# A change to a kernel

A Trainium2 kernel in Tile for eight cores. Each change is traced through the code before it is run; then its result is given, and at the end why.

## The inputs

From the reference program:

~~~python
kernel_name = 'mk_audio_tower_d1_tok_audfeat512_r4_f575de'
~~~

The reference program's inputs, by name, type and shape, before any split over the cores:

~~~text
x: bfloat16 [64, 256, 128]
L0_tok_W: bfloat16 [128, 640]
L0_tok_b: bfloat16 [128]
L0_tok_gamma: bfloat16 [128]
L0_tok_beta: bfloat16 [128]
L0_attn_pos_emb: bfloat16 [1, 511, 128]
L0_attn_Wq: bfloat16 [128, 128]
L0_attn_bq: bfloat16 [128]
L0_attn_Wk: bfloat16 [128, 128]
L0_attn_bk: bfloat16 [128]
L0_attn_Wv: bfloat16 [128, 128]
L0_attn_bv: bfloat16 [128]
L0_attn_Wp: bfloat16 [128, 128]
L0_attn_bp: bfloat16 [128]
L0_attn_Wo: bfloat16 [128, 128]
L0_attn_bo: bfloat16 [128]
L0_attn_pos_bias_u: bfloat16 [8, 16]
L0_attn_pos_bias_v: bfloat16 [8, 16]
L0_ffn_Wa: bfloat16 [3, 160, 160]
L0_ffn_ba: bfloat16 [3, 160]
L0_ffn_Ws: bfloat16 [3, 160, 160]
L0_ffn_bs: bfloat16 [3, 160]
~~~

## The kernel

This version passes the check below.

~~~python
import concourse.bass as bass
from concourse import mybir
from concourse.libnrt import (
    PhysicalAddress,
    get_dma_mask_from_physical,
    logical_to_physical_core_id,
)
F32 = mybir.dt.float32
BF16 = mybir.dt.bfloat16
F32R = mybir.dt.float32r
ALU = mybir.AluOpType
ACTF = mybir.ActivationFunctionType
ENG = mybir.EngineType
N_CORES = 8
NB = 8
T = 252
C = 128
H = 8
D = 16
R = 7
M = T // R
P = 511
IH = T // 2
SP2 = IH // 2
MH = M // 2
NEG1X2 = -1.0058441162109375
EPS = 1e-5
ALPHA2 = 3.2 * 3.2
GROUPS = [list(range(N_CORES))]
def input_shard_spec():
    return {"x": (("core_a", "core_b", "hbm"), None, None)}
def _block_mask(nc, t, n, w):
    nc.gpsimd.memset(t, 1.0)
    nc.gpsimd.affine_select(out=t, in_=t, compare_op=ALU.is_ge, fill=0.0, base=0,
                            pattern=[[-w, n]], channel_multiplier=1)
    nc.gpsimd.affine_select(out=t, in_=t, compare_op=ALU.is_ge, fill=0.0, base=w - 1,
                            pattern=[[w, n]], channel_multiplier=-1)
def kernel(tc, ins, outs):
    nc = tc.nc
    out = outs[0]
    x = ins["x"]
    nc.scalar.preload_act_table_set("natural_log_exp_and_others")
    with tc.sbuf_pool(name="const", bufs=1) as cp, tc.sbuf_pool(name="work", bufs=1) as wp:
        xs = wp.tile([128, NB, 2, C], BF16, name="xs")
        for q in range(2):
            nc.sync.dma_start(out=xs[:, 4 * q:4 * q + 4], in_=x[4 * q:4 * q + 4].rearrange("b (p s) c -> p b s c", s=2))
        w_tok = cp.tile([128, 5 * C], BF16, name="w_tok")
        nc.scalar.dma_start(out=w_tok[:], in_=ins["L0_tok_W"][:, :])
        ident = cp.tile([128, 128], BF16, name="ident")
        nc.gpsimd.memset(ident[:], 0.0)
        nc.gpsimd.affine_select(out=ident[:], in_=ident[:], compare_op=ALU.not_equal, fill=1.0, base=0,
                                pattern=[[-1, 128]], channel_multiplier=1)
        warm = cp.tile([128, 512], BF16, name="warm")
        nc.vector.memset(warm[:], 0.0)
        pe_s = cp.tile([128, 4, C], BF16, name="pe_s")
        pos = ins["L0_attn_pos_emb"][0]
        nc.vector.memset(pe_s[96:128, 3], 0.0)
        nc.scalar.dma_start(out=pe_s[:, 0:3], in_=pos[0:384].rearrange("(k p) c -> p k c", p=128))
        nc.scalar.dma_start(out=pe_s[0:127, 3], in_=pos[384:511])
        wts = {}
        for nm in ("Wp", "Wq", "Wk", "Wv", "Wo"):
            t = cp.tile([128, 128], BF16, name="w_" + nm)
            nc.sync.dma_start(out=t[:], in_=ins["L0_attn_" + nm][:, :])
            wts[nm] = t
        vecs = {}
        for nm, key in (("bp", "L0_attn_bp"), ("gamma", "L0_tok_gamma"), ("beta", "L0_tok_beta"), ("bq", "L0_attn_bq"),
                        ("bk", "L0_attn_bk"), ("bv", "L0_attn_bv"), ("bo", "L0_attn_bo")):
            t = cp.tile([128, 1], BF16, name="v_" + nm)
            nc.gpsimd.dma_start(out=t[:], in_=ins[key][:].unsqueeze(1))
            vecs[nm] = t
        for nm, key in (("u", "L0_attn_pos_bias_u"), ("v", "L0_attn_pos_bias_v")):
            t = cp.tile([128, 1], BF16, name="v_" + nm)
            nc.gpsimd.dma_start(out=t[:], in_=ins[key][:, :].flatten().unsqueeze(1))
            vecs[nm] = t
        cen = cp.tile([128, 128], BF16, name="cen")
        nc.vector.tensor_scalar(cen[:], ident[:], -1.0 / C, None, ALU.add)
        onesm = cp.tile([128, 32], BF16, name="onesm")
        nc.vector.memset(onesm[:], 1.0 / C)
        epst = cp.tile([128, 1], F32, name="epst")
        nc.vector.memset(epst[:], EPS)
        hmask = cp.tile([128, H], F32, name="hmask")
        _block_mask(nc, hmask[:], H, D)
        pmask = cp.tile([128, 2], F32, name="pmask")
        nc.vector.tensor_reduce(pmask[:], hmask[:].rearrange("p (t e) -> p e t", e=2), axis=mybir.AxisListType.X, op=ALU.add)
        self_ = cp.tile([128, 4, 128], F32, name="sel")
        nc.gpsimd.memset(self_[:], 0.0)
        nc.gpsimd.affine_select(out=self_[:], in_=self_[:], compare_op=ALU.not_equal, fill=1.0, base=0,
                                pattern=[[-32, 4], [0, 128]], channel_multiplier=1)
        sel = cp.tile([128, 4, 128], F32R, name="selr")
        nc.gpsimd.tensor_copy(sel[:], self_[:])
        xT = wp.tile([128, NB, 256], BF16, name="xT")
        hT = wp.tile([128, NB, 256], BF16, name="hT")
        zT = wp.tile([128, NB, 256], BF16, name="zT")
        nc.gpsimd.memset(hT[:, :, T:256], 0.0)
        nc.gpsimd.memset(zT[:, :, T:256], 0.0)
        qt = wp.tile([128, H, R, M, NB], BF16, name="qt")
        prep = cp.tile([128, H, 512], BF16, name="prep")
        nc.gpsimd.memset(prep[96:128].rearrange("p h x -> p (h x)").bitcast(F32), NEG1X2)
        for h in range(2):
            nc.vector.memset(qt[:, h], 0.0)
        vaug = wp.tile([128, 2, NB, H, D + 1], BF16, name="vaug")
        nc.any.memset(vaug[:, 1, :, :, D], 0.0)
        nc.any.memset(vaug[:, 0, :, :, D], 1.0)
        nc.any.memset(vaug[0:124, 1, :, :, D], 1.0)
        pts = [[wp.tile([128, 4, NB, 128], BF16, name=f"pt{k}{jb}") for jb in range(2)] for k in range(2)]
        for k in range(2):
            for jb in range(2):
                nc.any.memset(pts[k][jb][:, :, :, IH:128], 1.0)
        qv = wp.tile([128, R, M, NB], BF16, name="qv")
        kX = wp.tile([128, 2, 4, 256], BF16, name="kX")
        qX = wp.tile([128, 2, 2, 4, T], BF16, name="qX")
        w3 = {}
        for nm in ("Wq", "Wk"):
            w3[nm] = cp.tile([128, H, 48], BF16, name="w3" + nm)
            nc.gpsimd.memset(w3[nm][:], 0.0)
            nc.gpsimd.tensor_copy(w3[nm][:, :, 16:32], wts[nm][:].rearrange("c (h d) -> c h d", h=H))
        bqu = cp.tile([128, 1], F32, name="bqu")
        bqv = cp.tile([128, 1], F32, name="bqv")
        nc.vector.tensor_tensor(bqu[:], vecs["bq"][:], vecs["u"][:], ALU.add)
        nc.vector.tensor_tensor(bqv[:], vecs["bq"][:], vecs["v"][:], ALU.add)
        eye16 = cp.tile([128, D], F32, name="eye16")
        nc.vector.tensor_reduce(eye16[:], ident[:].rearrange("p (h d) -> p d h", h=H), axis=mybir.AxisListType.X, op=ALU.add)
        hm4 = cp.tile([128, 4], F32, name="hm4")
        nc.vector.tensor_tensor(hm4[:], hmask[:, 0:4], hmask[:, 4:8], ALU.add)
        em2 = cp.tile([128, 2], F32, name="em2")
        nc.vector.tensor_reduce(em2[:], hmask[:].rearrange("p (e t) -> p e t", e=2), axis=mybir.AxisListType.X, op=ALU.add)
        gsel = cp.tile([128, 4, 2, D], F32, name="gsel")
        for t in range(4):
            nc.vector.tensor_scalar(gsel[:, t], eye16[:].unsqueeze(1).to_broadcast([128, 2, D]), hm4[:, t:t + 1], None, ALU.mult)
        brhs = cp.tile([128, 2, 2], F32, name="brhs")
        nc.vector.tensor_scalar(brhs[:, 0], em2[:], bqu[:], None, ALU.mult)
        nc.vector.tensor_scalar(brhs[:, 1], em2[:], vecs["bk"][:], None, ALU.mult)
        bS = cp.tile([128, 3, 2], F32, name="bS")
        ngam = cp.tile([128, 1], F32, name="ngam")
        nc.vector.tensor_scalar(ngam[:], vecs["gamma"][:], -1.0, None, ALU.mult)
        stg = cp.tile([128, 8, 3], F32, name="stg")
        with tc.psum_pool(name="ps1", bufs=4) as pp:
            wps = pp.tile([128, 512], F32, name="cv3", bufs=1)
            for k in range(5):
                nc.tensor.matmul(wps[:], warm[:, 0:128], warm[:], start=True, stop=True)
            wT = cp.tile([128, 5, C], BF16, name="wT")
            def x_half(g):
                tx = pp.tile([128, 8, C], BF16, name="tx", tag="mm")
                ty = pp.tile([128, 8, C], BF16, name="ty", tag="mm")
                for b in range(4):
                    for s in range(2):
                        nc.tensor.transpose((tx if b < 2 else ty)[:, 2 * (b % 2) + s], xs[:, 4 * g + b, s], ident[:])
                for k, (t, eng) in enumerate(((tx, nc.vector.tensor_copy), (ty, nc.scalar.copy))):
                    dst = xT[:, 4 * g + 2 * k:4 * g + 2 * k + 2].rearrange("c b (p s) -> c b s p", s=2)
                    eng(dst, t[:, 0:4].rearrange("c (b s) p -> c b s p", s=2))
            x_half(0)
            tw = pp.tile([128, 8, C], BF16, name="tw", tag="mm")
            for k in range(5):
                nc.tensor.transpose(tw[:, k], w_tok[:, k * C:(k + 1) * C], ident[:])
            nc.vector.tensor_copy(wT[:], tw[:, 0:5])
            x_half(1)
            cv = []
            st = cp.tile([128, 4, 6], F32, name="st")
            for g in range(4):
                c_ps = pp.tile([128, 2, T], F32, name=f"cv{g}", bufs=1)
                for k in range(5):
                    nc.tensor.matmul(c_ps[:], wT[:, k], xT[:, 2 * g:2 * g + 2, k:k + T], start=(k == 0), stop=(k == 4))
                nc.vector.bn_stats(st[:, g], c_ps[:].rearrange("c b t -> c (b t)"))
                cv.append(c_ps)
            mv = cp.tile([128, 3], F32, name="mv")
            nc.vector.memset(mv[:, 0:1], float(NB * T))
            nc.vector.bn_aggr(mv[:, 1:3], st[:].rearrange("c g s -> c (g s)"))
            nc.vector.tensor_scalar(mv[:, 2:3], mv[:, 2:3], float(NB * T), None, ALU.mult)
            with tc.collective(replica_groups=GROUPS, shared_outs=[stg[:]], sems=1) as cc:
                (recv,) = cc.sems
                inc = cc.remote_dma_broadcast_einops(stg[:], mv[:], remote_sem=recv, repeat="R p f -> S p R f")
                cc.wait_inc(recv, inc, acquire=[stg[:]])
            for h in range(2, H):
                nc.any.memset(qt[:, h], 0.0)
            peT = cp.tile([128, 4, C], BF16, name="peT")
            tpe = pp.tile([128, 8, C], BF16, name="tpe", tag="mm")
            for k in range(4):
                nc.tensor.transpose(tpe[:, k], pe_s[:, k], ident[:])
            nc.scalar.copy(peT[:], tpe[:, 0:4])
            p_ps = pp.tile([128, 512], F32, name="p_ps", tag="mm")
            nc.tensor.matmul(p_ps[:], wts["Wp"][:], peT[:].rearrange("c k p -> c (k p)"), start=True, stop=True)
            pT = cp.tile([128, 512], BF16, name="pT")
            nc.scalar.activation(pT[:], p_ps[:], ACTF.Identity, bias=vecs["bp"][:])
            psq = cp.tile([128, P], BF16, name="psq")
            lam = cp.tile([128, 1], F32, name="lam")
            nc.scalar.activation(psq[:], pT[:, 0:P], ACTF.Square, accum_out=lam[:])
            blam = cp.tile([128, 32], BF16, name="blam")
            nc.vector.memset(blam[:], 0.0)
            nc.vector.tensor_scalar(blam[:, 0:H], hmask[:], lam[:], 1.0 / P, ALU.mult, ALU.mult)
            pdram = nc.dram_tensor("p_scratch", [H, D, 512], BF16)
            nc.sync.dma_start(out=pdram[:, :, :].rearrange("h d x -> (h d) x"), in_=pT[:])
            for r in range(R):
                nc.sync.dma_start(out=prep[r * D:(r + 1) * D, :, R - 1:512],
                                  in_=pdram[:, :, R - 1 - r:512 - r].rearrange("h d x -> d h x"))
            g_ps = pp.tile([128, 2, 2], F32, name="g_ps", tag="mm")
            nc.tensor.matmul(g_ps[:].rearrange("p a h -> p (a h)"), gsel[:].rearrange("p t b d -> p (t b d)"),
                             brhs[:].rearrange("p a h -> p (a h)"), start=True, stop=True)
            nc.vector.tensor_scalar(bS[:, 0], g_ps[:, 0], pmask[:, 0:1], None, ALU.mult)
            nc.vector.tensor_scalar(bS[:, 1], g_ps[:, 0], pmask[:, 1:2], None, ALU.mult)
            nc.vector.tensor_copy(bS[:, 2], g_ps[:, 1])
            b_ps = pp.tile([128, 1], F32, name="b_ps", tag="mm")
            nc.tensor.matmul(b_ps[:], wts["Wo"][:], vecs["bv"][:], start=True, stop=True)
            bcol = cp.tile([128, 1], F32, name="bcol")
            nc.vector.tensor_tensor(bcol[:], b_ps[:], vecs["bo"][:], ALU.add)
            def keep_warm(n):
                wps = pp.tile([128, 512], F32, name="wps2", tag="mm")
                for _ in range(n):
                    nc.tensor.matmul(wps[:], warm[:, 0:128], warm[:], start=True, stop=True)
            keep_warm(6)
            ab = cp.tile([128, 4], F32, name="ab")
            gmv = cp.tile([128, 2], F32, name="gmv")
            nc.vector.bn_aggr(gmv[:], stg[:].rearrange("c r s -> c (r s)"))
            nc.scalar.activation(ab[:, 0:1], gmv[:, 1:2], ACTF.Ln, bias=epst[:])
            nc.scalar.activation(ab[:, 0:1], ab[:, 0:1], ACTF.Exp, scale=-0.5)
            nc.vector.tensor_tensor(ab[:, 1:2], ab[:, 0:1], vecs["gamma"][:], ALU.mult)
            nc.vector.tensor_tensor(ab[:, 2:3], ab[:, 0:1], ngam[:], ALU.mult)
            nc.vector.scalar_tensor_tensor(ab[:, 3:4], gmv[:, 0:1], ab[:, 2:3], vecs["beta"][:], ALU.mult, ALU.add)
            bsl = [slice(2 * g, 2 * g + 2) for g in range(4)]
            for g in range(4):
                if g < 3:
                    nc.scalar.activation(hT[:, bsl[g], 0:T], cv[g][:], ACTF.Relu, bias=ab[:, 3:4], scale=ab[:, 1:2])
                else:
                    nc.vector.tensor_scalar(hT[:, bsl[g], 0:T], cv[g][:], ab[:, 1:2], ab[:, 3:4], ALU.mult, ALU.add)
                    nc.vector.tensor_scalar(hT[:, bsl[g], 0:T], hT[:, bsl[g], 0:T], 0.0, None, ALU.max)
            sq = wp.tile([128, 4, 2, T], BF16, name="sq")
            vr = pp.tile([128, 2, T], F32, name="vr", tag="mm")
            hcs = wp.tile([128, 4, 2, T], BF16, name="hcs")
            late = []
            for g in range(4):
                hc = pp.tile([128, 2, T], F32, name=f"cv{g}", bufs=1)
                nc.tensor.matmul(hc[:], cen[:], hT[:, bsl[g], 0:T], start=True, stop=True)
                if g < 2:
                    nc.vector.tensor_copy(hcs[:, g], hc[:])
                    nc.vector.tensor_tensor(sq[:, g], hcs[:, g], hcs[:, g], ALU.mult)
                else:
                    nc.scalar.activation(sq[:, g], hc[:], ACTF.Square)
                    late.append((g, hc))
            for g in range(4):
                nc.tensor.matmul(vr[32 * g:32 * g + 32], onesm[:], sq[:, g], start=True, stop=True, tile_position=(0, 32 * g))
            rl = wp.tile([128, 2, T], F32, name="rl")
            rs = wp.tile([128, 2, T], F32R, name="rs")
            nc.scalar.activation(rl[:], vr[:], ACTF.Ln, bias=epst[:])
            nc.scalar.activation(rs[:], rl[:], ACTF.Exp, scale=-0.5)
            for g, hc in late:
                nc.scalar.copy(hcs[:, g], hc[:])
            keep_warm(4)
            def mm_tile():
                return pp.tile([128, 512], F32, name="mmt", tag="mm")[:]
            def evac(on_act, o, i, bias):
                if on_act:
                    nc.scalar.activation(o, i, ACTF.Identity, bias=bias)
                else:
                    nc.vector.tensor_scalar(o, i, bias, None, ALU.add)
            def q_stack(e, sl, pp_, on_act, alloc=None):
                ps = (alloc or mm_tile)()[:, 0:2 * T].rearrange("p (j t) -> p j t", j=2)
                for j in range(2):
                    for t in range(4):
                        nc.tensor.matmul(ps[32 * t:32 * t + 32, j], w3["Wq"][:, 4 * e + t, 16 - 16 * sl:48 - 16 * sl],
                                         zT[:, 2 * (2 * pp_ + j) + sl, 0:T], start=True, stop=True, tile_position=(0, 32 * t))
                evac(on_act, qX[:, e, sl, 2 * pp_:2 * pp_ + 2], ps, bS[:, sl, e:e + 1])
            def k_stack(e, pp_, on_act, alloc=None):
                ps = (alloc or mm_tile)().rearrange("p (j t) -> p j t", j=2)
                for j in range(2):
                    for sl in range(2):
                        for t in range(4):
                            nc.tensor.matmul(ps[32 * t:32 * t + 32, j], w3["Wk"][:, 4 * e + t, 16 - 16 * sl:48 - 16 * sl],
                                             zT[:, 2 * (2 * pp_ + j) + sl], start=(j == 0 and sl == 0), stop=(j == 1 and sl == 1),
                                             tile_position=(0, 32 * t), skip_group_check=True)
                evac(on_act, kX[:, e, 2 * pp_:2 * pp_ + 2], ps, bS[:, 2, e:e + 1])
            for g in range(4):
                rb = pp.tile([128, 2, T], F32, name="rb", tag="mm")
                nc.tensor.matmul(rb[:], sel[:, g], rs[:], start=True, stop=True)
                nc.vector.tensor_tensor(zT[:, bsl[g], 0:T], hcs[:, g], rb[:], ALU.mult)
            for g in range(4):
                bs = bsl[g]
                q_ps = pp.tile([128, 2, T], F32, name="q_ps", tag="mm")
                nc.tensor.matmul(q_ps[:], wts["Wq"][:], zT[:, bs, 0:T], start=True, stop=True)
                qv_o = qv[:, :, :, bs].rearrange("c r m b -> c b m r")
                q_i = q_ps[:].rearrange("c b (m r) -> c b m r", r=R)
                if True:
                    nc.scalar.activation(qv_o, q_i, ACTF.Identity, bias=bqv[:])
                else:
                    nc.vector.tensor_scalar(qv_o, q_i, bqv[:], None, ALU.add)
            qdram = nc.dram_tensor("q_scratch", [H, D, R, M * NB], BF16)
            def stripe(e, h, r):
                e.dma_start(out=qt[r * D:(r + 1) * D, h, r], in_=qv[h * D:(h + 1) * D, r])
            def q_out(h0, h1):
                nc.sync.dma_start(out=qdram[h0:h1].rearrange("h d r x -> (h d) (r x)"),
                                  in_=qv[h0 * D:h1 * D].rearrange("c r m b -> c (r m b)"))
            def bounce(e, r, a, z):
                e.dma_start(out=qt[r * D:(r + 1) * D, a:z, r].rearrange("d h m b -> d h (m b)"),
                            in_=qdram[a:z, :, r].rearrange("h d x -> d h x"))
            for r in range(R):
                stripe(nc.sync if r < 2 else nc.gpsimd, 0, r)
            q_out(0, 4)
            qsq = wp.tile([128, R, M, NB], BF16, name="qsq")
            for g in range(2):
                bs = slice(4 * g, 4 * g + 4)
                nc.vector.tensor_tensor(qsq[:, :, :, bs], qv[:, :, :, bs], qv[:, :, :, bs], ALU.mult)
            qsf = qsq[:].rearrange("c r m b -> c (r m b)")
            q_stack(0, 0, 0, False)
            q_stack(0, 1, 0, True)
            q_stack(0, 0, 1, False)
            n_ps = pp.tile([128, 504], F32, name="n_ps", tag="mm")
            for g in range(4):
                nc.tensor.matmul(n_ps[32 * g:32 * g + 32], blam[:], qsf[:, g * 504:(g + 1) * 504], start=True, stop=True,
                                 tile_position=(0, 32 * g))
            clog = wp.tile([128, 504], F32, name="clog")
            crow = wp.tile([128, 504], BF16, name="crow")
            nc.scalar.activation(clog[:], n_ps[:], ACTF.Ln, scale=ALPHA2, bias=epst[:])
            nc.scalar.activation(crow[:], clog[:], ACTF.Exp, scale=0.5)
            qtr = qt[112:113].rearrange("p h r m b -> p h (r m b)")
            for g in range(4):
                e = (nc.sync, nc.gpsimd)[g % 2]
                e.dma_start(out=qtr[:, :, g * 504:(g + 1) * 504], in_=crow[32 * g:32 * g + H])
            for r in range(R):
                bounce((nc.gpsimd, nc.sync)[r % 2], r, 1, 4)
            q_out(4, 8)
            for r in range(R):
                bounce((nc.gpsimd, nc.sync)[r % 2], r, 4, 8)
            k_stack(0, 0, True)
            q_stack(0, 1, 1, False)
            k_stack(0, 1, True)
            for g in range(4):
                bs = bsl[g]
                v_ps = pp.tile([128, 2, 2, C], F32, name="v_ps", tag="mm")
                for b in range(2):
                    for jb in range(2):
                        nc.tensor.matmul(v_ps[:, jb, b], zT[:, 2 * g + b, jb * 128:jb * 128 + 128], wts["Wv"][:],
                                         start=True, stop=True)
                nc.vector.tensor_copy(vaug[:, :, bs, :, 0:D], v_ps[:].rearrange("j k b (h d) -> j k b h d", h=H))
            keep_warm(5)
        big = wp.tile([128, N_CORES, NB, 2, C], BF16, name="big")
        fin = wp.tile([128, 2, NB, C], BF16, name="fin")
        hP = wp.tile([128, NB, 2, 2, 64], BF16, name="hP")
        nc.gpsimd.memset(hP[:, :, :, :, SP2:64], 0.0)
        for ih in range(2):
            nc.gpsimd.tensor_scalar(hP[:, :, ih, :, 0:SP2],
                                    hT[:, :, ih * IH:ih * IH + IH].rearrange("c b (p s) -> c b s p", s=2),
                                    bcol[:], None, ALU.add)
        aTs = [[wp.tile([128, 4, 2, 64], BF16, name=f"aT{i}{q}") for q in range(2)] for i in range(2)]
        for ih in range(2):
            for q in range(2):
                nc.gpsimd.memset(aTs[ih][q][:, :, :, SP2:64], 0.0)
        rsum = wp.tile([128, 2, H, NB], F32, name="rsum")
        attn = [wp.tile([128, NB, H, D], BF16, name=f"attn{i}") for i in range(2)]
        with tc.psum_pool(name="ps2", bufs=1) as pp, \
                tc.collective(replica_groups=GROUPS, shared_outs=[big[:]], sems=4) as cc:
            om = pp.tile([128, 512], F32, name="om")
            def sunit(ih, e, k, jb, mid=None):
                ss = [pp.tile([128, 512], F32, name="s", tag="s", bufs=7) for _ in range(4)]
                i0 = ih * IH + k * 63
                for p in range(4):
                    for t in range(4):
                        sv = ss[t][:, 0:504].rearrange("j (i b) -> j b i", b=NB)
                        nc.tensor.matmul(sv[:, 2 * p:2 * p + 2], kX[32 * t:32 * t + 32, e, p, jb * 128:jb * 128 + 128],
                                         qX[32 * t:32 * t + 32, e, :, p, i0:i0 + 63],
                                         start=(p == 0), stop=False, skip_group_check=True, tile_position=(32 * t, 0))
                for t in range(4):
                    h = 4 * e + t
                    for mm in range(9):
                        m = ih * MH + k * 9 + mm
                        o = jb * 128 + 251 - R * m
                        nc.tensor.matmul(ss[t][:, mm * 56:(mm + 1) * 56], prep[:, h, o:o + 128],
                                         qt[:, h, :, m, :], start=False, stop=(mm == 8), skip_group_check=True)
                    nc.scalar.activation(pts[e][jb][:, t, :, 63 * k:63 * k + 63],
                                         ss[t][:, 0:504].rearrange("j (i b) -> j b i", b=NB), ACTF.Exp, scale=0.25)
                    if t == 1 and mid is not None:
                        mid()
            def s_tile():
                return pp.tile([128, 512], F32, name="s", tag="s", bufs=7)[:]
            def pv(ih, hs, o):
                nh = len(hs)
                o = o[:, 0:nh * NB * (D + 1)].rearrange("i (h b d) -> i h b d", h=nh, d=D + 1)
                n = nh * NB * 2
                for hh, h in enumerate(hs):
                    e, t = h // 4, h % 4
                    for b in range(NB):
                        for jb in range(2):
                            nc.tensor.matmul(o[:, hh, b], pts[e][jb][:, t, b], vaug[:, jb, b, h], start=(n == nh * NB * 2),
                                             stop=(n == 1), skip_group_check=True)
                            n -= 1
                hsl = slice(hs[0], hs[-1] + 1)
                nc.vector.reciprocal(rsum[:, ih, hsl], o[:, :, :, D])
                nc.vector.tensor_tensor(attn[ih][:, :, hsl].rearrange("i b h d -> i h b d"), o[:, :, :, 0:D],
                                        rsum[:, ih, hsl].unsqueeze(3).to_broadcast([128, nh, NB, D]), ALU.mult)
            def tail_t(ih, q, ps, on_act=False):
                tp = ps[:, 192:448].bitcast(BF16).rearrange("c (k i) -> c k i", k=4)
                for k in range(4):
                    nc.tensor.transpose(tp[:, k], attn[ih][:, 4 * q + k].rearrange("i h d -> i (h d)"), ident[:])
                src = tp[:, :, 0:IH].rearrange("c b (p s) -> c b s p", s=2)
                (nc.scalar.copy if on_act else nc.vector.tensor_copy)(aTs[ih][q][:, :, :, 0:SP2], src)
            def mm_y(ih, b0, ps):
                y = ps[:, 192:448].rearrange("i (k c) -> i k c", k=2)
                for k in range(2):
                    b = b0 + k
                    nc.tensor.matmul(y[:, k], hP[:, b, ih].rearrange("c s p -> c (s p)"), ident[:], start=(k == 0),
                                     stop=False, skip_group_check=True)
                    nc.tensor.matmul(y[:, k], aTs[ih][b // 4][:, b % 4].rearrange("c s p -> c (s p)"), wts["Wo"][:], start=False,
                                     stop=(k == 1), skip_group_check=True)
                return y
            sts = wp.tile([128, 2, NB, 6], F32, name="sts")
            mvs = wp.tile([128, 2, NB, 2], F32, name="mvs")
            sab = wp.tile([128, 2, 2, NB], F32, name="sab")
            y_sb = wp.tile([128, NB, C], F32, name="y_sb")
            def coefs(ih, bs):
                nc.vector.scalar_tensor_tensor(sab[:, ih, 1, bs], mvs[:, ih, bs, 0], -1.0, sab[:, ih, 0, bs], ALU.mult, ALU.mult)
                nc.vector.tensor_scalar(sab[:, ih, 0, bs], sab[:, ih, 0, bs], 1.0, None, ALU.add)
            def tail_y0(b0):
                y = mm_y(0, b0, om[:])
                nc.vector.tensor_copy(y_sb[:, b0:b0 + 2], y)
                for b in range(b0, b0 + 2):
                    nc.vector.bn_stats(sts[:, 0, b], y_sb[:, b])
                    nc.vector.bn_aggr(mvs[:, 0, b], sts[:, 0, b])
            def tail_r0():
                nc.scalar.activation(sab[:, 0, 0], mvs[:, 0, :, 1], ACTF.Ln, bias=epst[:])
                nc.scalar.activation(sab[:, 0, 0], sab[:, 0, 0], ACTF.Exp, scale=-0.5)
            def tail_f0():
                coefs(0, slice(0, NB))
                for b in range(NB):
                    nc.vector.tensor_scalar(fin[:, 0, b], y_sb[:, b], sab[:, 0, 0, b:b + 1], sab[:, 0, 1, b:b + 1],
                                            ALU.mult, ALU.add)
            def tail_1(q):
                bs = slice(4 * q, 4 * q + 4)
                ys = [mm_y(1, 4 * q + 2 * j, s_tile()) for j in range(2)]
                for k in range(4):
                    nc.vector.bn_stats(sts[:, 1, 4 * q + k], ys[k // 2][:, k % 2])
                for k in range(4):
                    nc.vector.bn_aggr(mvs[:, 1, 4 * q + k], sts[:, 1, 4 * q + k])
                nc.scalar.activation(sab[:, 1, 0, bs], mvs[:, 1, bs, 1], ACTF.Ln, bias=epst[:])
                nc.scalar.activation(sab[:, 1, 0, bs], sab[:, 1, 0, bs], ACTF.Exp, scale=-0.5)
                coefs(1, bs)
                for k in range(4):
                    b = 4 * q + k
                    if k >= 2:
                        nc.scalar.activation(fin[:, 1, b], ys[1][:, k % 2], ACTF.Identity, scale=sab[:, 1, 0, b:b + 1],
                                             bias=sab[:, 1, 1, b:b + 1])
                    else:
                        nc.vector.tensor_scalar(fin[:, 1, b], ys[0][:, k], sab[:, 1, 0, b:b + 1], sab[:, 1, 1, b:b + 1],
                                                ALU.mult, ALU.add)
            def own(ih, bs):
                for s in range(2):
                    o_ap = out[bs, ih * IH:ih * IH + IH, :].rearrange("b (p s) c -> s p b c", s=2)
                    nc.sync.dma_start(out=o_ap[s], in_=fin[64 * s:64 * s + SP2, ih, bs])
            def send(ih, qs, n):
                w = NB // n
                engs = [ENG.Pool, ENG.SP] if ih == 0 else [ENG.Pool, ENG.SP, ENG.Activation]
                p0 = 64 * ih
                for arm in tc.SwitchCoreId(engs):
                    rank = arm.logical % N_CORES
                    base = arm.logical - rank
                    phys = [logical_to_physical_core_id(base + r, arm.node_id_4) for r in range(N_CORES)]
                    if rank == 0 and ih == 0:
                        cc.wait_entry_barrier(synchronizes=[big[:]])
                    for q in qs:
                        bs = slice(q * w, q * w + w)
                        sem = cc.sems[ih + q]
                        if rank == 0:
                            own(ih, bs)
                            total = 2 * w * sum(bin(get_dma_mask_from_physical(phys[r], phys[0])).count("1")
                                            for r in range(1, N_CORES))
                            cc.wait_inc(sem, total, acquire=[big[p0:p0 + SP2, :, bs]])
                            for r in range(1, N_CORES):
                                e = nc.sync if ih == 0 or r % 2 else nc.scalar
                                o_ap = out[NB * r + q * w:NB * r + q * w + w, ih * IH:ih * IH + IH, :]
                                e.dma_start(out=o_ap.rearrange("b (p s) c -> p b (s c)", s=2),
                                            in_=big[p0:p0 + SP2, r, bs].rearrange("p b s c -> p b (s c)"))
                        else:
                            pa = PhysicalAddress.from_phys(phys[0], node_id=arm.node_id_4)
                            for s in range(2):
                                for b in range(q * w, q * w + w):
                                    cc.remote_dma(big[p0:p0 + SP2, rank, b, s], fin[64 * s:64 * s + SP2, ih, b], remote_sem=sem,
                                                  pid=pa.pnc, routing_id=pa.rid,
                                                  dma_engine_mask=get_dma_mask_from_physical(phys[rank], phys[0]))
            def run(ih, e, n, mid=None, end=None):
                sunit(ih, e, n % 2, n // 2, mid)
                if end is not None:
                    end()
            def omt():
                return om[:]
            with tc.manual_schedule(engines={ENG.PE}):
                run(0, 0, 0, None, lambda: q_stack(1, 0, 0, False, omt))
                run(0, 0, 1, lambda: q_stack(1, 1, 0, False, omt), lambda: k_stack(1, 0, False, omt))
                run(0, 0, 2, lambda: q_stack(1, 0, 1, False, omt), lambda: q_stack(1, 1, 1, False, omt))
                run(0, 0, 3, lambda: k_stack(1, 1, False, omt))
                for n in range(4):
                    run(0, 1, n, None, lambda: pv(0, [n], om))
                run(1, 0, 0, lambda: pv(0, [4], om), lambda: pv(0, [5], om))
                run(1, 0, 1, lambda: pv(0, [6], om), lambda: pv(0, [7], om))
                run(1, 0, 2, lambda: tail_t(0, 0, om), lambda: tail_t(0, 1, om))
                run(1, 0, 3, lambda: tail_y0(0), lambda: tail_y0(2))
                run(1, 1, 0, lambda: tail_y0(4), lambda: tail_y0(6))
                tail_r0()
                run(1, 1, 1, lambda: pv(1, [0], om), lambda: pv(1, [1], om))
                tail_f0()
            send(0, range(1), 1)
            with tc.manual_schedule(engines={ENG.PE}):
                run(1, 1, 2, lambda: pv(1, [2], om), lambda: pv(1, [3], om))
                run(1, 1, 3)
                pv(1, [4, 5], s_tile())
                pv(1, [6, 7], s_tile())
                tail_t(1, 0, s_tile())
                tail_t(1, 1, s_tile(), True)
                tail_1(0)
                tail_1(1)
            send(1, range(2), 2)
~~~

## The check

Each version is built for the chip and then run in the instruction-level simulator with its race detector on. The run must end, and the outputs must be finite and agree with the reference within bounds. A version can fail by a data race, a semaphore race, a deadlock, NaN or inf, wrong values, a read of memory that it has not written, or a refusal by the build. The simulator fills memory that was never written with NaN and refuses most reads of bytes that still belong to an earlier tile. Tile gives a tile its slot at its first write; tiles of one tag take their slots in the order in which the code first writes them, while other ready work may be reordered; a deadlock over slots is found when the kernel is built. The race detector takes semaphore waits and drains, with what follows from them, as order. Queue order serves between TensorE's matmuls and transposes, except in the row-tile case below; on another engine it does not order a compute instruction's write after an earlier compute instruction's read, whatever the distance. It also counts as data races, when nothing orders them, two engines on one PSUM bank and 32-partition quadrant, reads included; two matmuls from different row tiles of one tiling mode into one bank and quadrant; and two Pool instructions in which different Q7 cores both read or both write the same 16 partitions, the cores being counted from each operand's start partition. A wait on an engine's compute instruction covers its earlier compute instructions. Most reads of SBUF or PSUM bytes last written under another tensor's name are refused, padding included.

## Change 1, to the kernel above

~~~diff
--- before.py
+++ after.py
@@ -25,6 +25,9 @@
 MH = M // 2
 NEG1X2 = -1.0058441162109375
 EPS = 1e-5
+INV_LO = 1e-37
+INV_HI = 1e32
+V_MAX = 30.0
 ALPHA2 = 3.2 * 3.2
 GROUPS = [list(range(N_CORES))]
 def input_shard_spec():
@@ -342,13 +345,28 @@
         for ih in range(2):
             for q in range(2):
                 nc.gpsimd.memset(aTs[ih][q][:, :, :, SP2:64], 0.0)
+        flags = wp.tile([128, N_CORES], BF16, name="flags")
+        okf = wp.tile([128, 2, H * NB], F32, name="okf")
+        okv = wp.tile([128, 2 * NB * H * (D + 1)], BF16, name="okv")
+        okm = wp.tile([128, 2], F32, name="okm")
+        okb = wp.tile([128, 1], BF16, name="okb")
+        oki = wp.tile([1, 1], mybir.dt.int32, name="oki")
+        nc.gpsimd.tensor_scalar(okv[:], vaug[:].rearrange("j k b h d -> j (k b h d)"), 0.0, V_MAX, ALU.abs_max, ALU.is_le)
+        nc.gpsimd.tensor_reduce(okm[:, 0:1], okv[:], axis=mybir.AxisListType.X, op=ALU.min)
+        big2 = nc.dram_tensor("big2", [N_CORES, 2, 2, SP2, NB * C], BF16)
         rsum = wp.tile([128, 2, H, NB], F32, name="rsum")
         attn = [wp.tile([128, NB, H, D], BF16, name=f"attn{i}") for i in range(2)]
         with tc.psum_pool(name="ps2", bufs=1) as pp, \
-                tc.collective(replica_groups=GROUPS, shared_outs=[big[:]], sems=4) as cc:
+                tc.collective(replica_groups=GROUPS, shared_outs=[big[:], flags[:], big2[:, :, :, :, :]], sems=5) as cc:
             om = pp.tile([128, 512], F32, name="om")
-            def sunit(ih, e, k, jb, mid=None):
-                ss = [pp.tile([128, 512], F32, name="s", tag="s", bufs=7) for _ in range(4)]
+            def scores(ss, ih, e, k, jb, t, rows):
+                h = 4 * e + t
+                for mm in range(9):
+                    m = ih * MH + k * 9 + mm
+                    o = jb * 128 + 251 - R * m
+                    nc.tensor.matmul(ss[t][:, mm * 56:(mm + 1) * 56], prep[0:rows, h, o:o + 128],
+                                     qt[0:rows, h, :, m, :], start=False, stop=(mm == 8), skip_group_check=True)
+            def content(ss, ih, e, k, jb):
                 i0 = ih * IH + k * 63
                 for p in range(4):
                     for t in range(4):
@@ -356,13 +374,11 @@
                         nc.tensor.matmul(sv[:, 2 * p:2 * p + 2], kX[32 * t:32 * t + 32, e, p, jb * 128:jb * 128 + 128],
                                          qX[32 * t:32 * t + 32, e, :, p, i0:i0 + 63],
                                          start=(p == 0), stop=False, skip_group_check=True, tile_position=(32 * t, 0))
+            def sunit(ih, e, k, jb, mid=None):
+                ss = [pp.tile([128, 512], F32, name="s", tag="s", bufs=7) for _ in range(4)]
+                content(ss, ih, e, k, jb)
                 for t in range(4):
-                    h = 4 * e + t
-                    for mm in range(9):
-                        m = ih * MH + k * 9 + mm
-                        o = jb * 128 + 251 - R * m
-                        nc.tensor.matmul(ss[t][:, mm * 56:(mm + 1) * 56], prep[:, h, o:o + 128],
-                                         qt[:, h, :, m, :], start=False, stop=(mm == 8), skip_group_check=True)
+                    scores(ss, ih, e, k, jb, t, 128)
                     nc.scalar.activation(pts[e][jb][:, t, :, 63 * k:63 * k + 63],
                                          ss[t][:, 0:504].rearrange("j (i b) -> j b i", b=NB), ACTF.Exp, scale=0.25)
                     if t == 1 and mid is not None:
@@ -420,23 +436,23 @@
                 for b in range(NB):
                     nc.vector.tensor_scalar(fin[:, 0, b], y_sb[:, b], sab[:, 0, 0, b:b + 1], sab[:, 0, 1, b:b + 1],
                                             ALU.mult, ALU.add)
-            def tail_1(q):
+            def tail_1(q, ih=1):
                 bs = slice(4 * q, 4 * q + 4)
-                ys = [mm_y(1, 4 * q + 2 * j, s_tile()) for j in range(2)]
+                ys = [mm_y(ih, 4 * q + 2 * j, s_tile()) for j in range(2)]
                 for k in range(4):
-                    nc.vector.bn_stats(sts[:, 1, 4 * q + k], ys[k // 2][:, k % 2])
+                    nc.vector.bn_stats(sts[:, ih, 4 * q + k], ys[k // 2][:, k % 2])
                 for k in range(4):
-                    nc.vector.bn_aggr(mvs[:, 1, 4 * q + k], sts[:, 1, 4 * q + k])
-                nc.scalar.activation(sab[:, 1, 0, bs], mvs[:, 1, bs, 1], ACTF.Ln, bias=epst[:])
-                nc.scalar.activation(sab[:, 1, 0, bs], sab[:, 1, 0, bs], ACTF.Exp, scale=-0.5)
-                coefs(1, bs)
+                    nc.vector.bn_aggr(mvs[:, ih, 4 * q + k], sts[:, ih, 4 * q + k])
+                nc.scalar.activation(sab[:, ih, 0, bs], mvs[:, ih, bs, 1], ACTF.Ln, bias=epst[:])
+                nc.scalar.activation(sab[:, ih, 0, bs], sab[:, ih, 0, bs], ACTF.Exp, scale=-0.5)
+                coefs(ih, bs)
                 for k in range(4):
                     b = 4 * q + k
                     if k >= 2:
-                        nc.scalar.activation(fin[:, 1, b], ys[1][:, k % 2], ACTF.Identity, scale=sab[:, 1, 0, b:b + 1],
-                                             bias=sab[:, 1, 1, b:b + 1])
+                        nc.scalar.activation(fin[:, ih, b], ys[1][:, k % 2], ACTF.Identity, scale=sab[:, ih, 0, b:b + 1],
+                                             bias=sab[:, ih, 1, b:b + 1])
                     else:
-                        nc.vector.tensor_scalar(fin[:, 1, b], ys[0][:, k], sab[:, 1, 0, b:b + 1], sab[:, 1, 1, b:b + 1],
+                        nc.vector.tensor_scalar(fin[:, ih, b], ys[0][:, k], sab[:, ih, 0, b:b + 1], sab[:, ih, 1, b:b + 1],
                                                 ALU.mult, ALU.add)
             def own(ih, bs):
                 for s in range(2):
@@ -503,4 +519,77 @@
                 tail_t(1, 1, s_tile(), True)
                 tail_1(0)
                 tail_1(1)
+            rflat = rsum[:].rearrange("i a h b -> i a (h b)")
+            nc.gpsimd.tensor_scalar(okf[:], rflat, INV_LO, None, ALU.is_ge)
+            nc.gpsimd.scalar_tensor_tensor(okf[:], rflat, INV_HI, okf[:], ALU.is_le, ALU.mult)
+            nc.gpsimd.tensor_reduce(okm[:, 1:2], okf[:].rearrange("i a x -> i (a x)"), axis=mybir.AxisListType.X, op=ALU.min)
+            nc.gpsimd.tensor_tensor(okb[:], okm[:, 0:1], okm[:, 1:2], ALU.mult)
+            inc = cc.remote_dma_broadcast_einops(flags[:].unsqueeze(2), okb[:], remote_sem=cc.sems[3], repeat="R p f -> S p R f")
+            cc.wait_inc(cc.sems[3], inc, acquire=[flags[:]])
             send(1, range(2), 2)
+            n_ok = s_tile()[0:1, 0:N_CORES]
+            nc.tensor.matmul(n_ok, pts[0][0][:, 0, 0, IH:IH + 1], flags[:], start=True, stop=True)
+            nc.vector.tensor_reduce(oki[:], n_ok, axis=mybir.AxisListType.X, op=ALU.min)
+            n_good = nc.values_load(oki[0:1, 0:1], min_val=0, max_val=128)
+            with tc.If(n_good < 128):
+                sbm = wp.tile([128, 2, 4, 504], BF16, name="sbm")
+                mx = wp.tile([128, H, 4, 4], BF16, name="mx")
+                mxT = wp.tile([128, IH], BF16, name="mxT")
+                mdram = nc.dram_tensor("m_scratch", [128, IH], BF16)
+                for ih in range(2):
+                    for e in range(2):
+                        for k in range(2):
+                            for jb in range(2):
+                                ss = [pp.tile([128, 512], F32, name="s", tag="s", bufs=7) for _ in range(4)]
+                                content(ss, ih, e, k, jb)
+                                for t in range(4):
+                                    scores(ss, ih, e, k, jb, t, 112)
+                                    (nc.scalar.copy if t % 2 else nc.vector.tensor_copy)(sbm[:, jb, t], ss[t][:, 0:504])
+                            for t in range(4):
+                                tps = s_tile().bitcast(BF16).rearrange("i (c j) -> i c j", c=4)
+                                for ch in range(4):
+                                    for jb in range(2):
+                                        nc.tensor.transpose(tps[0:IH, ch, jb * 128:jb * 128 + 128],
+                                                            sbm[:, jb, t, ch * IH:ch * IH + IH], ident[:])
+                                nc.vector.tensor_reduce(mx[0:IH, 4 * e + t, 2 * ih + k], tps[0:IH, :, 0:T],
+                                                        axis=mybir.AxisListType.X, op=ALU.max)
+                mps = s_tile().bitcast(BF16)[:, 0:IH]
+                nc.tensor.transpose(mps, mx[0:IH].rearrange("i h k c -> i (h k c)"), ident[0:IH, 0:IH])
+                nc.vector.tensor_copy(mxT[:], mps)
+                nc.sync.dma_start(out=mdram[:, :], in_=mxT[:])
+                mview = mdram[:, :].rearrange("(h c) f -> h (c f)", h=H).rearrange("h (m r b) -> h r m b", r=R, b=NB)
+                for h in range(H):
+                    for r in range(R):
+                        nc.sync.dma_start(out=qt[112:113, h, r], in_=mview[h:h + 1, r])
+                for ih in range(2):
+                    for e in range(2):
+                        for n in range(4):
+                            sunit(ih, e, n % 2, n // 2)
+                        for h in range(4 * e, 4 * e + 4):
+                            pv(ih, [h], s_tile())
+                    for q in range(2):
+                        tail_t(ih, q, s_tile())
+                    for q in range(2):
+                        tail_1(q, ih)
+            for arm in tc.SwitchCoreId([ENG.Pool, ENG.SP]):
+                rank = arm.logical % N_CORES
+                base = arm.logical - rank
+                phys = [logical_to_physical_core_id(base + r, arm.node_id_4) for r in range(N_CORES)]
+                with tc.If(n_good < 128):
+                    if rank == 0:
+                        for ih in range(2):
+                            own(ih, slice(0, NB))
+                        total = 4 * sum(bin(get_dma_mask_from_physical(phys[r], phys[0])).count("1") for r in range(1, N_CORES))
+                        cc.wait_inc(cc.sems[4], total, acquire=[big2[:, :, :, :, :]])
+                        for r in range(1, N_CORES):
+                            for ih in range(2):
+                                o_ap = out[NB * r:NB * r + NB, ih * IH:ih * IH + IH, :].rearrange("b (p s) c -> s p b c", s=2)
+                                for s in range(2):
+                                    nc.sync.dma_start(out=o_ap[s], in_=big2[r, ih, s].rearrange("p (b c) -> p b c", b=NB))
+                    else:
+                        pa = PhysicalAddress.from_phys(phys[0], node_id=arm.node_id_4)
+                        for ih in range(2):
+                            for s in range(2):
+                                cc.remote_dma(big2[rank, ih, s], fin[64 * s:64 * s + SP2, ih].rearrange("p b c -> p (b c)"),
+                                              remote_sem=cc.sems[4], pid=pa.pnc, routing_id=pa.rid,
+                                              dma_engine_mask=get_dma_mask_from_physical(phys[rank], phys[0]))
~~~

### Trace

1. Hunks in order.
   - Constants `INV_LO`, `INV_HI`, `V_MAX`.
   - New `wp` tiles `flags`, `okf`, `okv`, `okm`, `okb`, `oki`; two Pool instructions on `vaug`; DRAM `big2`.
   - The collective takes `flags` and `big2` as further `shared_outs`, and `sems=5`.
   - `sunit` is split into `content` and `scores(..., rows)`.
   - `tail_1` gains `ih=1`.
   - After the manual schedule: Pool checks of `rsum`, a flag broadcast on `cc.sems[3]`, then `send(1, ...)`, a count matmul, `values_load`, and a `tc.If` recomputation with new tiles `sbm`, `mx`, `mxT` and DRAM `m_scratch`.
   - A last `SwitchCoreId` with an inner `If` resends through `big2` on `cc.sems[4]`.

2. The `sunit` split. With `rows=128`, `prep[0:128, h, o:o+128]` and `qt[0:128, h, :, m, :]` are the old operands. The call order is the same: 16 content matmuls, then for each t 9 score matmuls and an Exp. The ordinary path is unchanged. `tail_1(0)` and `tail_1(1)` default to ih=1, the old index. Both close.

3. The check on `vaug`. Its count is 2·8·8·17 = 2176 elements, matching `okv`. Columns 0 to 15 come from the `v_ps` copies and column 16 from the memsets, so every byte is written. Rows 124 to 127 at jb=1 come from `zT[:, :, T:256]`, which was zeroed, so they are 0. `abs_max` with 0.0 and then `is_le` 30 gives 1 or 0. Pool reads and writes SBUF only here, and all operands start at partition 0, so core k keeps to its own partitions.

4. The check on `rsum`. Does any row go unwritten? `pv` uses `pts[e][jb][:, t, b]`, all 128 columns, and columns 126 and 127 hold 1.0, so rows 126 and 127 hold finite sums. The two `pv(1, ...)` pairs write heads 4 to 7 before the reads. `okf` is [128, 2, 64], as `rflat` is. Multiplying `okm[:,0:1]` by `okm[:,1:2]` gives 0 or 1, exact in BF16.

5. The count. `pts[0][0][:, 0, 0, IH:IH+1]` is a column of ones, 128×1; `flags` is 128×8; the output is 1×8 in one bank. Each core's count is 128 when every row passes. The min, written to int32 `oki`, is 128, so `n_good < 128` is false. VectorE reads PSUM here, which the Trainium skill allows. All cores receive the same eight flags, so all take the same branch. This closes.

6. Semaphores. `send(0)` uses index 0, `send(1)` uses 1 and 2, the flags 3 and the resend 4, so the five are distinct. The resend total is 4 DMAs per sender (2 ih × 2 s), matching `total = 4 * sum(...)`. `wait_entry_barrier(synchronizes=[big[:]])` names only `big`. How the builder treats entry to `flags` and `big2` is not in the printed lines, although the first collective also broadcasts into `stg` with no explicit barrier call. This stays open.

7. Shapes in the fallback. The `s_tile()` bitcast to BF16 has 1024 columns, split as 4×256. Each transpose takes [128,126] to [126,128], at chunk ends 128 and 256. `mx[0:126]` is 126×128; the identity slice is 126×126; the output is 128×126. PSUM: `om` plus 7 slots of `s` is 8 banks, as before. Four `ss` tiles, then `tps` tiles that are read at once, stay within seven slots.

8. SBUF space. The new tiles have no shared tag, and both pools have `bufs=1`, so each name holds its own slot, padded to 32 bytes per partition. The growth is not small: `sbm` is 2·4·504·2 = 8064 and `okv` is 4352. A full sum is due.

9. Pool `const`, bytes per partition:
   - `w_tok` 1280, `ident` 256, `warm` 1024, `pe_s` 1024, five `w_*` 1280, nine `v_*` 288: 5152.
   - `cen` 256, `onesm` 64, `epst`/`hmask`/`pmask` 96, `sel` and `selr` 4096: 9664.
   - `prep` 8192, two `w3` 1536, `bqu`/`bqv` 64, `eye16` 64, `hm4`/`em2` 64: 19584.
   - `gsel` 512, `brhs`/`bS`/`ngam` 96, `stg` 96, `wT` 1280, `st` 96, `mv` 32: 21696.
   - `peT` 1024, `pT` 1024, `psq` 1024, `lam` 32, `blam` 64, `bcol`/`ab`/`gmv` 96: 24960.

10. Pool `work` before the change:
   - `xs`, `xT`, `hT`, `zT` 16384; `qt` 8·7·36·8·2 = 32256: 48640.
   - `vaug` 4352, four `pt` 32768, `qv` 4032, `kX` 4096, `qX` 8064: 101952.
   - `sq` 4032, `hcs` 4032, `rl` 2016, `rs` 2016, `qsq` 4032, `clog` 2016, `crow` 1024: 121120.
   - `big` 8·8·2·128·2 = 32768, `fin` 4096, `hP` 4096, four `aT` 4096: 166176.
   - `rsum` 512, two `attn` 4096, `sts` 384, `mvs` 128, `sab` 128, `y_sb` 4096: 175520.
   Together with `const` this is 200480.

11. The limit. The Trainium skill's SBUF page gives 224 KiB active per partition less 16 KiB of DMA-descriptor scratch, about 208 KiB, or 212992 bytes. The base fits with about 12,400 to spare, which agrees with the passing kernel.

12. The additions: `flags` 32, `okf` 512, `okv` 4352, `okm` 32, `okb` 32, `oki` 32, `sbm` 8064, `mx` 256, `mxT` 256, in all 13568. The new total is 214048, which is 1056 bytes over 212992. Could a tile inside `tc.If` escape the sum? `sbm = wp.tile(...)` comes from the same `wp`, which is still open together with `cp`. Could an early tile such as `xs` give up its bytes? Slots are shared through a tag, and no new name repeats an old one. The overflow follows under one slot per tag. An allocator that hands dead slots to other tags would remove it, and no printed line shows one.

13. Forecast. The dataflow of the ordinary path holds, and the guard reads 128 on sound data. The barrier for `flags` is a possible fault at run time. The space overflow would be met earlier, at the build, on every schedule: 214048 bytes against about 212992. The remaining doubt is the exact usable size and whether dead slots are recycled. The forecast is a refusal for lack of SBUF.

Verdict before the run: the build refuses it (chance of passing: 36 in 100).

### Result

The version was refused by the build.

~~~text
AssertionError: tensor_scalar on nc.gpsimd: op0=abs_max and op1=is_le must each be one of bypass, add, subtract, mult, max, min, is_equal, is_gt, is_ge, is_le, is_lt, the Pool engine's TENSOR_SCALAR op set (neuron-cc: NCC_IXCG966 "Instruction engine check failed (Pool)"; a bit-vector op pair is a Vector-engine-only form there, NCC_IBIR766). not_equal and the bit-vector ops run on nc.vector.tensor_scalar; divide, pow, mod and abs_max on neither engine's tensor_scalar
~~~

## Trying a fix

The build rejects `nc.gpsimd.tensor_scalar` with op0 `abs_max` and op1 `is_le`; the printed Pool op set holds `is_le` but not `abs_max`. The change's only such call fills `okv` from `vaug` with `0.0, V_MAX, ALU.abs_max, ALU.is_le`. Step 3 examined its values and partitions, not its legality. Moving it to VectorE would not help, since the message excludes `abs_max` from both engines' `tensor_scalar`. The repair must bound both signs with accepted ops: a row's absolute maximum is at most 30 exactly when its maximum is at most 30 and its minimum at least -30. Reducing first needs two numbers, not the 4352-byte `okv`. The Trainium skill's GPSIMD page gives free-axis reductions to VectorE, so the Pool reductions and the Pool `scalar_tensor_tensor` are likely refusals of the same kind and move too.

~~~diff
--- before.py
+++ after.py
@@ -348,10 +348,13 @@
         flags = wp.tile([128, N_CORES], BF16, name="flags")
         okf = wp.tile([128, 2, H * NB], F32, name="okf")
-        okv = wp.tile([128, 2 * NB * H * (D + 1)], BF16, name="okv")
+        vmm = wp.tile([128, 2], F32, name="vmm")
         okm = wp.tile([128, 2], F32, name="okm")
         okb = wp.tile([128, 1], BF16, name="okb")
         oki = wp.tile([1, 1], mybir.dt.int32, name="oki")
-        nc.gpsimd.tensor_scalar(okv[:], vaug[:].rearrange("j k b h d -> j (k b h d)"), 0.0, V_MAX, ALU.abs_max, ALU.is_le)
-        nc.gpsimd.tensor_reduce(okm[:, 0:1], okv[:], axis=mybir.AxisListType.X, op=ALU.min)
+        vflat = vaug[:].rearrange("j k b h d -> j (k b h d)")
+        nc.vector.tensor_reduce(vmm[:, 0:1], vflat, axis=mybir.AxisListType.X, op=ALU.max)
+        nc.vector.tensor_reduce(vmm[:, 1:2], vflat, axis=mybir.AxisListType.X, op=ALU.min)
+        nc.vector.tensor_scalar(okm[:, 0:1], vmm[:, 0:1], V_MAX, None, ALU.is_le)
+        nc.vector.scalar_tensor_tensor(okm[:, 0:1], vmm[:, 1:2], -V_MAX, okm[:, 0:1], ALU.is_ge, ALU.mult)
         big2 = nc.dram_tensor("big2", [N_CORES, 2, 2, SP2, NB * C], BF16)
         rsum = wp.tile([128, 2, H, NB], F32, name="rsum")
@@ -522,6 +525,6 @@
             rflat = rsum[:].rearrange("i a h b -> i a (h b)")
             nc.gpsimd.tensor_scalar(okf[:], rflat, INV_LO, None, ALU.is_ge)
-            nc.gpsimd.scalar_tensor_tensor(okf[:], rflat, INV_HI, okf[:], ALU.is_le, ALU.mult)
-            nc.gpsimd.tensor_reduce(okm[:, 1:2], okf[:].rearrange("i a x -> i (a x)"), axis=mybir.AxisListType.X, op=ALU.min)
+            nc.vector.scalar_tensor_tensor(okf[:], rflat, INV_HI, okf[:], ALU.is_le, ALU.mult)
+            nc.vector.tensor_reduce(okm[:, 1:2], okf[:].rearrange("i a x -> i (a x)"), axis=mybir.AxisListType.X, op=ALU.min)
             nc.gpsimd.tensor_tensor(okb[:], okm[:, 0:1], okm[:, 1:2], ALU.mult)
             inc = cc.remote_dma_broadcast_einops(flags[:].unsqueeze(2), okb[:], remote_sem=cc.sems[3], repeat="R p f -> S p R f")
~~~

No `abs_max` remains, and the moved calls use VectorE forms present elsewhere in the kernel. The flag is still 0 or 1 in `okm`. Replacing `okv` (4352 bytes) by `vmm` (32) turns step 12's 214048 into 209728, under 212992, so the space fault should not follow. What remains is code that the build had not reached: the `flags` broadcast and its barrier, `values_load`, and remote sends inside a nested `tc.If`. Chance of passing: 50 in 100.

The patched version passed the check.

The pass confirms that replacing `abs_max` cures the refusal for the check; no chip ran the patched version. Whether Pool would have refused the moved `scalar_tensor_tensor` and reductions is untested, so moving them may be unneeded. The forecast's "VectorE forms present elsewhere" is too wide: outside these calls `is_ge` stands only on `nc.gpsimd`, and `is_le` stands nowhere. The patch gives up those Pool placements and the per-element test of `vaug`. No other printed line uses `abs_max`.

## Why change 1 failed

Each op of a Pool `tensor_scalar` has to be in the set that Pool accepts, and the builder asserts this when it meets the call, before any question of slots or order. The rule comes from the message. Before the change the only Pool `tensor_scalar` was the one that fills `hP`, with `ALU.add`, which is in the set.

On a chip. The build refuses this version, so no program exists and nothing reaches a chip.

The trace in hindsight. The forecast of a refusal was right, but by a wrong cause: step 13 predicted "a refusal for lack of SBUF". Step 3 held the real line and checked its memory and partitions, never its op set; its "gives 1 or 0" describes an instruction that cannot be built. Step 13's "the guard reads 128 on sound data" fell with it.

The sums in steps 9 to 12 recount to 200480 and 214048, but no message mentions space. The patched version, at 209728 by the same count, lies below the limit of step 11, so its pass neither shows nor refutes the overflow. Step 6's doubt is answered for the check: the patched version passed with the barrier line still naming only `big`. Whether that run entered the recomputation under `tc.If` is not shown.

To carry over. When a change adds Pool `tensor_scalar` instructions, check each op against the set Pool accepts before checking shapes and space; `abs_max` is in neither engine's `tensor_scalar` set.
